# A change to a kernel

A Trainium2 kernel in raw Bass. Each change is traced through the code before it is run; then its result is given, and at the end why.

## The inputs

From the reference program:

~~~python
kernel_name = 'mk_audio_tower_d1_tok_audfeat1024_r4_93ba7c'
~~~

The reference program's inputs, by name, type and shape:

~~~text
x: float32 [32, 375, 256]
L0_tok_conv_w: float32 [256, 256, 2]
L0_tok_conv_b: float32 [256]
L0_tok_ln_gamma: float32 [256]
L0_tok_ln_beta: float32 [256]
L0_attn_W_q: float32 [256, 256]
L0_attn_W_k: float32 [256, 256]
L0_attn_W_v: float32 [256, 256]
L0_attn_W_o: float32 [256, 256]
L0_attn_W_down_kv: float32 [256, 64]
L0_attn_W_up_k: float32 [64, 256]
L0_attn_W_up_v: float32 [64, 256]
L0_ffn_gate_w: float32 [16, 256]
L0_ffn_Wg: float32 [16, 1024, 256]
L0_ffn_Wu: float32 [16, 1024, 256]
L0_ffn_Wd: float32 [16, 256, 1024]
L0_ffn_Sg: float32 [512, 256]
L0_ffn_Su: float32 [512, 256]
L0_ffn_Sd: float32 [256, 512]
~~~

## The kernel

This version passes the check below. Parts that the changes do not touch are left out, as marked.

~~~python
import numpy as np
import concourse.bass as bass
from concourse import mybir
from contextlib import ExitStack
F32, F16, I32 = mybir.dt.float32, mybir.dt.float16, mybir.dt.int32
ALU = mybir.AluOpType
ACT = mybir.ActivationFunctionType
AX = mybir.AxisListType
B, S, D = 32, 188, 256
HT = S // 2
TILES = 2 * B
T = B * S
NH, HD = 16, 16
E, CAP = 16, 2 * T // 16
FF, SF = 4 * D, 2 * D
DL = 64
ROW = D + E
WSCALE = 64.0
HSCALE = 4.0
EPS = 1e-5
RING = 4
CG = 4
CH = T // 8
NJ = CH // HT
SLOT_A, SLOT_B = 24, 32
SLOT_TILES = 6
GROUP = 4
# ... lines 28 to 38 stand in the diff
LEAD = 11
KR = 3 * HD
CW = 3 * 128
# ... lines 42 to 52 stand in the diff
W_SG = W_GATE + 2 * E
W_SU, W_SD = W_SG + 2 * SF, W_SG + 4 * SF
W_ALL = W_SD + 4 * D
class Chain:
    def __init__(self, eng, sem):
        self.eng, self.sem, self.base, self.n = eng, sem, 0, 0
    def link(self, ins):
        self.mark(ins)
        self.wait()
    def mark(self, ins):
        ins.then_inc(self.sem, 1)
        self.n += 1
    def wait(self):
        self.eng.wait_ge(self.sem, self.base + self.n)
    def enter(self, i, per):
        self.start, self.per, self.n = self.base + self.n, per, 0
        self.base = self.start + i * per
    def leave(self, trips):
        assert self.n == self.per, (self.n, self.per)
        self.base, self.n = self.start + trips * self.per, 0
def build(nc, x_t, conv_w, conv_b, gamma, beta, wq, wk_t, wv_t, wo, w_down, w_up_k, w_up_v, gate, s_g, s_u, s_d,
          e_g, e_u, e_d, const, select, blank, value_rows, out):
    xtab = nc.dram_tensor("token_table", (T, ROW), F32)
    sctab = nc.dram_tensor("score_table", (E, T), F32)
# ... lines 77 to 80 left out
    with ctx:
        def sb(name, shape, dt=F32):
            return ctx.enter_context(nc.sbuf_tensor(name, shape, dt))
        def sem(name):
            return ctx.enter_context(nc.semaphore(name))
        PSUM = ctx.enter_context(nc.psum_tensor("psum", [128, 8 * 512], F32))
        bank = [PSUM[:, 512 * i:512 * (i + 1)] for i in range(8)]
        C = sb("constants", [128, C_ALL])
        ident = C[:, C_ID:C_ID + 128]
        H = sb("hidden", [128, TILES, D])
        MV = sb("mean_var", [128, TILES, 2])
        RSTD = sb("rstd", [128, TILES, 1])
        WH = sb("weights_hi", [128, W_ALL], F16)
        WL = sb("weights_lo", [128, W_ALL], F16)
        ARENA = sb("arena", [128, 25000])
        class Place:
            def __init__(self, at=0):
                self.at = at
            def __call__(self, cols, dt=F32):
                words = cols if dt in (F32, I32) else (cols + 1) // 2
                v = ARENA[:, self.at:self.at + words]
                self.at += words
                assert self.at <= 25000, self.at
                return v if dt == F32 else v.bitcast(dt)
        at0 = Place()
        WS = at0(W_ALL)
# ... lines 107 to 123 left out
        at2.at = W_ALL
# ... lines 125 to 128 left out
        XF, QF, KF, VF = at2(2 * S), at2(2 * S), at2(2 * S), at2(2 * D)
# ... lines 130 to 140 left out
        at2.at = max(at2.at, at0.at)
        MT = [at2(S, F16) for _ in range(2)]
        V = [at2(3 * HP * 32) for _ in range(2)]
        at3 = Place()
# ... lines 145 to 173 stand in the diff
        XG = [at6(SLOT_TILES * ROW) for _ in range(2)]
        XGH, XGL = at6(2 * CAP, F16), at6(2 * CAP, F16)
        HEH, HEL = at6(8 * CAP, F16), at6(8 * CAP, F16)
# ... lines 177 to 232 left out
        def conv_groups(eng, body):
# ... lines 234 to 237 left out
                body(2 * i + 1, 1, 2)
            body(B // 2 - 2, 0, 3)
# ... lines 240 to 252 stand in the diff
        sh_out = [sem("sh_out0"), sem("sh_out1")]
# ... lines 254 to 260 stand in the diff
        idx_ready, xg_in, xg_set = sem("idx_ready"), [sem("xg_in0"), sem("xg_in1")], sem("xg_set")
        xgt_done, xgh_ready, xgl_ready = sem("xgt_done"), sem("xgh_ready"), sem("xgl_ready+2")
        egu_done, egel_ready, ehf_ready, ehh_ready, ehl_ready = (
            sem(n) for n in ("egu_done", "egel_ready", "ehf_ready+2", "ehh_ready", "ehl_ready+4"))
# ... lines 265 to 271 left out
        def slot_rows(m):
            return 128 if m < SLOT_TILES - 1 else CAP - 128 * (SLOT_TILES - 1)
        down_bank = (4, 5, 0, 1, 2, 3)
        def tokens(b):
# ... lines 276 to 290 stand in the diff
        @block.sync
        def _(sp):
            sp.dma_start(C[:, :], const).then_inc(const_in, 16)
            for dst, src in ((WKT, wk_t), (WVT, wv_t), (WDN, w_down)):
                sp.dma_start(dst.rearrange("p (c n) -> p c n", c=2), src.rearrange("(c p) n -> p c n", p=128)).then_inc(fold_in, 16)
# ... lines 296 to 298 left out
            for dst, src in ((BIAS, conv_b), (GAM, gamma), (BET, beta)):
                sp.dma_start(dst, src.rearrange("(a n) -> a n", a=1).broadcast_to((128, D))).then_inc(bias_in, 16)
# ... lines 301 to 325 left out
            def rows(dram, c, h2, low):
                return dram[c, low, :, :, :].rearrange("c (a h d) n -> h d (c a) n", h=2, d=HD)[h2]
            def read(blocks, dense, dram, c, lows, par, landed):
                for h2 in range(2):
                    for r in range(3):
# ... lines 331 to 333 left out
                        else:
                            dst = dense[par][p:p + HD, :].rearrange("p (a n) -> p a n", n=S)
# ... lines 336 to 341 left out
            def spread_halves(b, par):
# ... lines 343 to 366 left out
                if valid(c):
# ... lines 368 to 372 left out
                    for g in range(4):
                        sp.dma_start(RD[64 * (g % 2):64 * (g % 2) + 64, g // 2 * S:(g // 2 + 1) * S],
                                     heads[g].unsqueeze(1).broadcast_to((4, HD, S))).then_inc(rd_in, 16)
                write(k_dram, b + 3, KS2, kl_ready, k_out)
# ... lines 377 to 428 stand in the diff
                    hold(sp)
                    load(e, i)
            meet(sp)
        @block.gpsimd
        def _(pool):
# ... lines 434 to 488 left out
            meet(pool)
            def low_hidden(dst, f, hi, ready_in, count, ready):
# ... lines 491 to 519 stand in the diff
                hold(pool)
            def gather(par, m):
                n = slot_rows(m)
                nc.gpsimd.indirect_dma_start(
                    XG[par][0:n, m * ROW:(m + 1) * ROW], None, xtab[:, :],
                    bass.IndirectOffsetOnAxis(ap=IDXG[par][0:n, m:m + 1], axis=0)).then_inc(xg_in[par], 16)
# ... lines 526 to 560 left out
        def _(act):
            def copy(dst, src, scale=1.0):
                return nc.scalar.activation(dst, src, ACT.Copy, scale=scale)
# ... lines 564 to 622 left out
            def values(c, par):
# ... lines 624 to 629 left out
                for t, p0, n, q0, at, h2 in ((0, 0, 128, 0, 0, 0), (1, 64, 64, 0, 0, 1), (2, 0, 64, 64, 0, 1), (1, 0, TAIL, 0, D, 0), (2, 64, TAIL, 0, D, 1)):
                    src = VF[q0:q0 + n, at:at + D].rearrange("p (a h d) -> p a h d", h=2, d=HD)[:, :, h2, :]
                    dst = V[par][p0:p0 + n, :].rearrange("p (t a w) -> p t a w", t=3, w=32)[:, t, :, 0:HD]
# ... lines 633 to 670 left out
                    elif j == 7:
                        high(KS2[:, 0:2 * S], KF, b + 3, kf_ready, kh_ready, k_out)
# ... lines 673 to 678 stand in the diff
                copy(TOKH[:, k, :, at], turned_rows(b)).then_inc(rth_ready, 1)
            high_rows(0)
# ... lines 681 to 717 stand in the diff
                copy(WEH[par][:, c], WST[:, c], WSCALE).then_inc(wh_ready[i], 1)
            def high_tokens(e):
                for i in range(4):
                    act.wait_ge(xgt_done, 4 * e + i + 1)
                    c, t0, n = i % 2, 512 * (i // 2), (512, CAP - 512)[i // 2]
                    copy(XGH[:, c * CAP + t0:c * CAP + t0 + n], bank[6 + c][:, 0:n]).then_inc(xgh_ready, 1)
# ... lines 724 to 744 left out
        def _(dve):
# ... lines 746 to 751 left out
            for c in range(4):
                half = WS[:, W_CONV + 256 * c + 128 * (c % 2):W_CONV + 256 * c + 128 * (c % 2) + 128]
# ... lines 754 to 898 left out
            nc.vector.reciprocal(RSTD[0:HT, :, 0], SD2[0:HT, :]).then_inc(rstd2_done, 1)
            dve.wait_ge(rstd2_done, 1)
            def low_rows(b):
# ... lines 902 to 911 stand in the diff
                nc.vector.tensor_tensor(exps, logits, most.unsqueeze(3).broadcast_to((HT, 4, 4, E)), ALU.subtract).then_inc(lsub_done, 1)
# ... lines 913 to 927 stand in the diff
            find = Chain(dve, search)
            find.mark(nc.vector.tensor_copy(BITI, C[:, C_BIT:C_BIT + 32]))
            find.link(nc.vector.memset(THR, 0))
            def decide(r):
                dve.wait_ge(total_done, r + 1)
                find.link(nc.vector.tensor_scalar(GAIN, bank[7][:, 0:1], float(CAP), C[:, C_BIT + r:C_BIT + r + 1], ALU.is_ge, ALU.mult))
                find.link(nc.vector.tensor_tensor(THR, THR, GAIN, ALU.bitwise_or))
            def count(r):
                if r == 0:
# ... lines 937 to 945 stand in the diff
            def first_of_equal():
                dve.wait_ge(gt_total, 1)
                step.link(nc.vector.tensor_scalar(NEED, bank[6][:, 0:1], -1.0, float(CAP), ALU.mult, ALU.add))
# ... lines 949 to 959 left out
            def whole_slots():
# ... lines 961 to 963 left out
                step.wait()
                step.link(nc.vector.tensor_scalar(SAI[0:HT, :], SLI[0:HT, :], 5, None, ALU.arith_shift_right))
            def parts_of_slots():
# ... lines 967 to 1013 stand in the diff
                    ranks_of_hits()
                if s == done + 5:
                    slots_of_hits()
                if s == done + 6:
# ... lines 1018 to 1047 stand in the diff
                    dst = IDX[32 * i:32 * i + 32, :, :].rearrange("p (q k) m -> p q k m", k=QE)[:, :, ei]
                    nc.vector.tensor_copy(dst, src[:, :, :, i]).then_inc(idx_listed, 1)
            dve.sem_inc(xgl_ready, 2)
            dve.sem_inc(ehf_ready, 2)
            dve.sem_inc(eo_ready, 2)
            def low_expert(e, i, h, par):
                dve.wait_ge(wh_ready[i], 2 * e + h + 1)
                c = slice((2 * i + h) * 1024, (2 * i + h + 1) * 1024)
                nc.vector.scalar_tensor_tensor(WEL[par][:, c], WST[:, c], WSCALE, WEH[par][:, c],
                                               ALU.mult, ALU.subtract).then_inc(wl_ready[i], 1)
            def low_tokens(e, par, steps):
# ... lines 1059 to 1065 left out
                rows = XG[par].rearrange("p (m n) -> p m n", n=ROW)[:, :, bass.ds(D + e, 1)]
# ... lines 1067 to 1092 left out
        def _(pe):
# ... lines 1094 to 1245 left out
                    weigh(b, par, j)
                    job(b, par, j)
# ... lines 1248 to 1260 stand in the diff
                    n = 0
                    for c in range(2):
                        w = slice(w0 + c * SF + m * 128, w0 + c * SF + (m + 1) * 128)
# ... lines 1264 to 1269 stand in the diff
                if i + u == 0:
# ... lines 1271 to 1280 stand in the diff
                    x = slice(c * CHUNK + (2 * i + u) * HT, c * CHUNK + (2 * i + u + 1) * HT)
                    for a, w_ in split3(SHH[k % 2][:, x], SHL[k % 2][:, x], WH[:, w], WL[:, w]):
                        last = mm(bank[4 + i][0:HT, u * D:(u + 1) * D], a, w_, start=n == 0, stop=n == 11)
# ... lines 1284 to 1315 stand in the diff
            for s in range(STEPS):
                k, m = divmod(s, 4)
                if m == 0:
                    pe.wait_ge(rtl_ready, 2 * k + 2)
# ... lines 1320 to 1369 stand in the diff
                    pe.wait_ge(xg_set, 2)
                for i in steps:
# ... lines 1372 to 1378 left out
            def expert(e, par, first, last_):
# ... lines 1380 to 1400 left out
                for m in range(SLOT_TILES):
                    rows = slot_rows(m)
# ... lines 1403 to 1419 left out
def constants():
# ... lines 1421 to 1425 left out
    pos = np.arange(S)
    for t in range(3):
# ... lines 1428 to 1435 stand in the diff
    return c
def score_tables():
# ... lines 1438 to 1469 left out
~~~

## The check

Each version is built for the chip and then run in the instruction-level simulator with its race detector on. The run must end, and the outputs must be finite and agree with the reference within bounds. A version can fail by a data race, a semaphore race, a deadlock, NaN or inf, wrong values, a read of memory that it has not written, or a refusal by the build. The simulator fills memory that was never written with NaN and refuses most reads of bytes that still belong to an earlier tile.

## Change 1, to the kernel above

~~~diff
--- before.py
+++ after.py
@@ -28,11 +28,13 @@
 CHUNK = 2 * S
 KS = T // CHUNK
 STEPS = 4 * KS
-PREP = 15
-WHOLE = 5
+PREP = 8
+XRING = 6
 QUADS = 4
-FIRST = 23
+LOGITS = 8
+FIRST = 17
 ROUNDS = 30
+HOT = FIRST + ROUNDS + 8
 QE = 4
 QC = QE * 64
 HP = NH // 2
@@ -42,11 +44,11 @@
 HS = CW // 2
 TAIL = S - 128
 C_ID, C_ONES, C_LOW, C_DECAY = 0, 128, 256, 384
-C_TOK = C_DECAY + 3 * S
-C_BIT = C_TOK + 64
+C_VAL = C_DECAY + 3 * S
+C_BASE = C_VAL + 8
+C_BIT = C_BASE + 8
 C_EPS = C_BIT + 32
-C_ROW = C_EPS + 1
-C_EPS64 = C_ROW + 1
+C_EPS64 = C_EPS + 1
 C_ALL = C_EPS64 + 1
 W_CONV, W_Q, W_K, W_V, W_O = 0, 1024, 1536, 2048, 2560
 W_GATE = 3072
@@ -145,29 +147,31 @@
         TOKH, TOKL = (at3(2 * T, F16).rearrange("p (k c n) -> p k c n", k=KS, c=2) for _ in range(2))
         prep = at3.at
         XR = [at3(2 * D) for _ in range(RING)]
+        LT, SCT = ([Place(prep + (2 * i + j) * 2 * D)(CHUNK) for j in range(2)] for i in range(2))
         PSC = at3(TILES * E)
-        LT = at3(CHUNK)
-        SCT = [at3(2 * HT) for _ in range(2)]
-        LMAX, LSUM, LINV = at3(E), at3(E), at3(E)
+        SPARE = at3(256)
+        LMAX, LSUM, LINV = ([at3(E) for _ in range(2)] for _ in range(3))
         SD2 = at3(TILES)
-        B16, A16 = (Place(at3.at + i * CH)(8 * 128, F16) for i in range(2))
+        XR += [Place(at3.at + i * 2 * D)(2 * D) for i in range(2)]
+        A16, B16 = (Place(at3.at + i * CH)(8 * 128, F16) for i in range(2))
         SC8, HIT = at3(CH), at3(CH)
         BITI, THR, CAND, GAIN, COUNT = at3(32, I32), at3(1, I32), at3(1, I32), at3(1, I32), at3(1)
         CGT, CEQ, NEED, LASTC, OFF = at3(1), at3(1), at3(1), at3(1), at3(1)
-        I32T, ILOW = (Place(at3.at + i * CHUNK)(E // QE * SLOT_A) for i in range(2))
+        OFFSET = Place(at3.at)(2 * 8 * SLOT_A)
+        I32T = at3(E // QE * SLOT_A)
         SGEL, SHF = [at3(CHUNK) for _ in range(2)], [at3(CHUNK) for _ in range(RING)]
         SHH, SHL = ([at3(4 * CHUNK, F16) for _ in range(2)] for _ in range(2))
         SOUT = [at3(4 * D) for _ in range(2)]
         at5 = Place(prep)
         ONE, EQ, RANK = at5(CH), at5(CH), at5(CH)
-        SLI, TH16 = at5(8 * 128, I32), at5(8 * 128, F16)
+        SLI = at5(8 * 128, I32)
         SAI = Place(prep)(8 * 128, I32)
-        BO = [Place(i * 4096)(SLOT_B * QC, F16) for i in range(2)]
+        BO = [Place(i * T)(SLOT_B * QC, F16) for i in range(2)]
         HW = H[:, :, :].rearrange("p t n -> p (t n)")
-        AO = [HW[:, 9216:9216 + 24 * QC].bitcast(F16), Place(8192)(2 * 24 * QC, F16)]
+        AO = [HW[:, i * 12 * QC:(i + 1) * 12 * QC].bitcast(F16) for i in range(2)]
         IDX = sb("slot_tokens", [128, E, SLOT_TILES], I32)
-        WEH = [HW[:, i * 3072:(i + 1) * 3072].bitcast(F16) for i in range(2)]
-        WEL = [HW[:, 6144 + i * 3072:6144 + (i + 1) * 3072].bitcast(F16) for i in range(2)]
+        WEH = [HW[:, (1 - i) * 6144:(1 - i) * 6144 + 3072].bitcast(F16) for i in range(2)]
+        WEL = [HW[:, (1 - i) * 6144 + 3072:(2 - i) * 6144].bitcast(F16) for i in range(2)]
         EO = [HW[:, 12288 + i * 1536:12288 + (i + 1) * 1536] for i in range(2)]
         at6 = Place()
         WST = Place(25000 - 3 * 2048)(3 * 2048)
@@ -240,13 +244,13 @@
             body(B // 2 - 1, 1, 3)
         def hsplit(ap):
             return ap.rearrange("p (t n) -> p t n", t=2)
-        row_ready, row_out = [sem("row_ready0"), sem("row_ready1")], [sem(f"row_out{i}") for i in range(RING)]
+        row_ready, row_out = [sem("row_ready0"), sem("row_ready1")], [sem(f"row_out{i}") for i in range(XRING)]
         rt_done, rth_ready, rtl_ready = sem("rt_done"), sem("rth_ready"), sem("rtl_ready")
         lg_done, lt_ready, lb_done = sem("lg_done"), sem("lt_ready"), sem("lb_done")
         lmax_done, lsub_done, lexp_done = sem("lmax_done"), sem("lsub_done"), sem("lexp_done")
         lsum_done, score_ready, sct_done, sct_ready = sem("lsum_done"), sem("score_ready"), sem("sct_done"), sem("sct_ready")
         rstd2_in, rstd2_done = sem("sd_of_h1"), sem("rstd_of_h1")
-        score_out, sct_out = sem("score_out"), [sem("sct_out0"), sem("sct_out1")]
+        score_out, sct_out = sem("score_out"), sem("sct_out")
         sc8_in, gu_done, gel_ready, hf_ready, hh_ready, hl_ready = (
             sem(n) for n in ("sc8_in", "gu_done", "gel_ready", "hf_ready", "hh_ready", "hl_ready"))
         down_done, sh_added = sem("down_done"), sem("sh_added")
@@ -254,7 +258,7 @@
         search, count_ready, total_done = sem("search"), sem("count_ready"), sem("total_done")
         slots, gt_total, offs_done, slot_t_done, hot_ready, hot_used, hot_a, hot_row = (
             sem(n) for n in ("slots", "gt_total", "offs_done", "slot_t_done", "hot_ready", "hot_used", "hot_a", "hot_row"))
-        idx_done, idx_listed, ones_ready = sem("idx_done"), sem("idx_listed"), sem("ones_ready")
+        idx_listed, ones_ready = sem("idx_listed"), sem("ones_ready")
         w_in = [sem(f"w_in{i}") for i in range(3)]
         wh_ready = [sem(f"wh_ready{i}") for i in range(3)]
         wl_ready = [sem(f"wl_ready{i}") for i in range(3)]
@@ -276,15 +280,31 @@
             return b // 2, slice(b % 2 * S, b % 2 * S + S)
         def turned_rows(b):
             return bank[6 + b % 2][:, 0:2 * S].rearrange("p (c n) -> p c n", c=2)
+        def on_pool(b):
+            return b % 8 in (1, 3, 6)
+        def rows_ready(eng, b):
+            pooled = on_pool(b)
+            eng.wait_ge(row_ready[pooled], sum(on_pool(a) == pooled for a in range(b + 1)))
         def normal_rows(eng, tensor_scalar, b):
-            if b >= RING:
-                eng.wait_ge(rt_done, b - RING + 1)
-                eng.wait_ge(row_out[b % RING], 16 * (b // RING))
+            if b >= XRING:
+                eng.wait_ge(rt_done, b - XRING + 1)
+                eng.wait_ge(row_out[b % XRING], 32 * (b // XRING))
             for qt in range(2):
                 t = 2 * b + qt
-                last = tensor_scalar(XR[b % RING][0:HT, qt * D:(qt + 1) * D], H[0:HT, t, :], MV[0:HT, t, 0:1],
+                last = tensor_scalar(XR[b % XRING][0:HT, qt * D:(qt + 1) * D], H[0:HT, t, :], MV[0:HT, t, 0:1],
                                      RSTD[0:HT, t, :], ALU.subtract, ALU.mult)
-            last.then_inc(row_ready[b % 2], 1)
+            last.then_inc(row_ready[on_pool(b)], 1)
+        def row_batches(s, pooled):
+            return [b for b in range(XRING + 4 * s, min(XRING + 4 * s + 4, B)) if on_pool(b) == pooled]
+        def turned_batches(s, late):
+            first = 4 * s + 2 + 2 * late
+            return range(first, min(first + 2, B))
+        def in_two(eng, dst, src, landed):
+            for rows in (slice(0, 80), slice(80, HT)):
+                eng.dma_start(dst[rows], src[rows]).then_inc(landed, 16)
+        def row_slots_out(eng, slots_):
+            for i in slots_:
+                eng.wait_ge(row_out[i], 32 * len(range(i, B, XRING)))
         passed = sem("waits_passed")
         def hold(eng):
             eng.sem_inc(passed, 1)
@@ -377,52 +397,51 @@
             batches(sp, spread_halves)
             meet(sp)
             def rows_out(b):
-                sp.wait_ge(row_ready[b % 2], b // 2 + 1)
-                sp.dma_start(xtab[b * S:(b + 1) * S, 0:D].rearrange("(t p) n -> p t n", p=HT),
-                             XR[b % RING][0:HT, :].rearrange("p (t n) -> p t n", t=2)).then_inc(row_out[b % RING], 16)
+                rows_ready(sp, b)
+                in_two(sp, xtab[b * S:(b + 1) * S, 0:D].rearrange("(t p) n -> p t n", p=HT),
+                       XR[b % XRING][0:HT, :].rearrange("p (t n) -> p t n", t=2), row_out[b % XRING])
             def scores_out(q):
                 sp.wait_ge(score_ready, q + 1)
-                sp.dma_start(xtab[q * 16 * HT:(q + 1) * 16 * HT, D:ROW].rearrange("(t p) n -> p t n", p=HT),
-                             PSC[0:HT, q * 16 * E:(q + 1) * 16 * E].rearrange("p (t n) -> p t n", n=E)).then_inc(score_out, 16)
-            def turned_scores_out(q):
-                sp.wait_ge(sct_ready, q + 1)
-                for h in range(2):
-                    sp.dma_start(sctab[:, (2 * q + h) * CH:(2 * q + h + 1) * CH].rearrange("e (t n) -> t e n", n=HT),
-                                 SCT[q % 2][:, h * HT:(h + 1) * HT]).then_inc(sct_out[q % 2], 16)
+                in_two(sp, xtab[q * 16 * HT:(q + 1) * 16 * HT, D:ROW].rearrange("(t p) n -> p t n", p=HT),
+                       PSC[0:HT, q * 16 * E:(q + 1) * 16 * E].rearrange("p (t n) -> p t n", n=E), score_out)
+            def turned_scores_out(q2):
+                sp.wait_ge(sct_ready, q2 + 1)
+                for h in range(4):
+                    sp.dma_start(sctab[:, (4 * q2 + h) * CH:(4 * q2 + h + 1) * CH].rearrange("e (t n) -> t e n", n=HT),
+                                 SCT[q2][:, h * HT:(h + 1) * HT]).then_inc(sct_out, 16)
             def chunk_out(k):
                 sp.wait_ge(sh_added, 2 * k + 2)
-                sp.dma_start(out[k * CHUNK:(k + 1) * CHUNK, :].rearrange("(t p) n -> p t n", p=HT),
-                             SOUT[k % 2][0:HT, :].rearrange("p (t n) -> p t n", t=4)).then_inc(sh_out[k % 2], 16)
-            for b in range(RING):
+                in_two(sp, out[k * CHUNK:(k + 1) * CHUNK, :].rearrange("(t p) n -> p t n", p=HT),
+                       SOUT[k % 2][0:HT, :].rearrange("p (t n) -> p t n", t=4), sh_out[k % 2])
+            for b in range(XRING):
                 rows_out(b)
             for s in range(STEPS):
                 k, m = divmod(s, 4)
-                if RING + 2 * s < B:
-                    rows_out(RING + 2 * s)
-                    rows_out(RING + 2 * s + 1)
-                if m == 2 and 1 <= k <= QUADS:
-                    scores_out(k - 1)
-                if m == 0 and 2 <= k <= QUADS + 1:
-                    turned_scores_out(k - 2)
-                if s == 4 * QUADS + 4:
-                    for par in range(2):
-                        sp.wait_ge(sct_out[par], 32 * QUADS // 2)
+                for b in range(XRING + 4 * s, min(XRING + 4 * s + 4, B)):
+                    rows_out(b)
+                if s == LOGITS + 5:
+                    turned_scores_out(0)
+                if s == LOGITS + 6:
+                    turned_scores_out(1)
+                    sp.wait_ge(sct_out, 64 * 2)
+                    row_slots_out(sp, (4, 5))
                     sp.dma_start(SC8, sctab[:, :].rearrange("e (c n) -> (e c) n", c=8)).then_inc(sc8_in, 16)
-                if m == 3 and 1 <= k <= WHOLE:
-                    chunk_out(k - 1)
-                if m == 2 and k >= WHOLE + 2:
+                    for q in range(QUADS):
+                        scores_out(q)
+                if m == 2 and k >= 2:
                     chunk_out(k - 2)
             for k in range(KS - 2, KS):
                 chunk_out(k)
+            sp.wait_ge(down_done, STEPS)
             def load(e, i):
                 src = (e_g, e_u, e_d)[i]
                 sp.dma_start(WST[:, i * 2048:(i + 1) * 2048], src[e, :, :]).then_inc(w_in[i], 16)
-            sp.wait_ge(down_done, STEPS)
             load(0, 0)
             for par in range(2):
-                sp.wait_ge(sh_out[par], 16 * (KS // 2))
+                sp.wait_ge(sh_out[par], 32 * (KS // 2))
             load(0, 1)
             load(0, 2)
+            sp.wait_ge(xg_in[0], 16 * SLOT_TILES)
             with sp.Fori(1, E) as e:
                 for i in range(3):
                     sp.wait_ge(wl_ready[i], 2 * e)
@@ -491,29 +510,29 @@
                 pool.wait_ge(ready_in, count)
                 nc.gpsimd.tensor_tensor(dst, f, hi, ALU.subtract).then_inc(ready, 1)
             pool.wait_ge(rstd2_done, 1)
-            normal_rows(pool, nc.gpsimd.tensor_scalar, 1)
-            normal_rows(pool, nc.gpsimd.tensor_scalar, 3)
+            for b in range(XRING):
+                if on_pool(b):
+                    normal_rows(pool, nc.gpsimd.tensor_scalar, b)
             for s in range(STEPS):
                 k, m = divmod(s, 4)
-                if RING + 2 * s < B:
-                    normal_rows(pool, nc.gpsimd.tensor_scalar, RING + 2 * s + 1)
+                for b in row_batches(s, True):
+                    normal_rows(pool, nc.gpsimd.tensor_scalar, b)
                 c = slice(m * CHUNK, (m + 1) * CHUNK)
                 low_hidden(SHL[k % 2][:, c], SHF[m], SHH[k % 2][:, c], hh_ready, s + 1, hl_ready)
                 if s == FIRST:
                     pool.wait_ge(rt_done, B)
-                    for i in range(RING):
-                        pool.wait_ge(row_out[i], 16 * (B // RING))
-                    pool.wait_ge(score_out, 16 * QUADS)
-                    for par in range(2):
-                        pool.wait_ge(sct_out[par], 32 * QUADS // 2)
+                    row_slots_out(pool, range(XRING))
+                    pool.wait_ge(score_out, 32 * QUADS)
+                    pool.wait_ge(sct_out, 64 * 2)
                     nc.gpsimd.memset(ONE, 1.0).then_inc(ones_ready, 1)
-            pool.sem_inc(ehl_ready, RING)
-            pool.wait_ge(idx_listed, 16)
+            pool.wait_ge(hot_used, 3)
             for par in range(2):
                 nc.gpsimd.memset(XG[par][96:128, (SLOT_TILES - 1) * ROW:], 0.0).then_inc(xg_set, 1)
             for par in range(2):
-                pool.wait_ge(sh_out[par], 16 * (KS // 2))
+                pool.wait_ge(sh_out[par], 32 * (KS // 2))
+            pool.sem_inc(ehl_ready, RING)
             pool.wait_ge(xg_set, 2)
+            pool.wait_ge(idx_listed, 16)
             def list_slots(place, e, par, count):
                 nc.gpsimd.tensor_copy(place[par], IDX[:, e, :]).then_inc(idx_ready, 1)
                 pool.wait_ge(idx_ready, count)
@@ -673,6 +692,12 @@
             batches(act, batch)
             meet(act)
             nc.scalar.activation(SD2[0:HT, :], MV[0:HT, :, 1], ACT.Sqrt, bias=C[0:HT, C_EPS:C_EPS + 1]).then_inc(rstd2_in, 1)
+            def values_of_slots(q, half):
+                act.wait_ge(hot_a, q + 1)
+                ao = AO[q % 2][0:HT, :].rearrange("p (a j w) -> p a j w", a=SLOT_A, j=NJ)
+                for j in range(4 * half, 4 * half + 4):
+                    last = copy(ao[:, :, j], ao[:, :, j], C[0:HT, C_VAL + j:C_VAL + j + 1])
+                last.then_inc(hot_row, 1)
             def high_rows(b):
                 act.wait_ge(rt_done, b + 1)
                 k, at = tokens(b)
@@ -681,37 +706,43 @@
             high_rows(1)
             for s in range(STEPS):
                 k, m = divmod(s, 4)
+                for b in turned_batches(s, 0):
+                    high_rows(b)
                 act.wait_ge(gu_done, s + 1)
                 if s >= 2:
                     act.wait_ge(hf_ready, s - 1)
                 nc.scalar.activation(SGEL[s % 2], bank[2 * (s % 2)][:, 0:CHUNK], ACT.Gelu, scale=1.0 / WSCALE).then_inc(gel_ready, 1)
-                if s < PREP:
-                    high_rows(2 * s + 2)
-                if m == 1 and 1 <= k <= QUADS:
-                    act.wait_ge(lsub_done, k)
-                    v = PSC[0:HT, (k - 1) * 16 * E:k * 16 * E]
-                    nc.scalar.activation(v, v, ACT.Exp, scale=1.0 / WSCALE).then_inc(lexp_done, 1)
+                if s in (LOGITS + 2, LOGITS + 4):
+                    for q in range(s - LOGITS - 2, s - LOGITS):
+                        act.wait_ge(lsub_done, q + 1)
+                        v = PSC[0:HT, q * 16 * E:(q + 1) * 16 * E]
+                        nc.scalar.activation(v, v, ACT.Exp, scale=1.0 / WSCALE).then_inc(lexp_done, 1)
                 act.wait_ge(hf_ready, s + 1)
                 if m == 0 and k >= 2:
                     act.wait_ge(down_done, 4 * k - 4)
                 copy(SHH[k % 2][:, m * CHUNK:(m + 1) * CHUNK], SHF[m]).then_inc(hh_ready, 1)
-                if s < PREP:
-                    high_rows(2 * s + 3)
-                if m == 3 and 1 <= k <= QUADS:
-                    act.wait_ge(sct_done, k)
-                    if k >= 3:
-                        act.wait_ge(sct_out[(k - 1) % 2], 32 * ((k - 1) // 2))
-                    copy(SCT[(k - 1) % 2], bank[5][:, 0:2 * HT]).then_inc(sct_ready, 1)
-                if m == 3 and k < QUADS:
-                    act.wait_ge(lg_done, k + 1)
-                    if k >= 1:
-                        act.wait_ge(lb_done, k)
-                    copy(LT, bank[4][:, 0:CHUNK]).then_inc(lt_ready, 1)
+                for b in turned_batches(s, 1):
+                    high_rows(b)
+                if s in (LOGITS, LOGITS + 2):
+                    for i in range(2):
+                        q = s - LOGITS + i
+                        act.wait_ge(lg_done, q + 1)
+                        if s == LOGITS:
+                            row_slots_out(act, (i,))
+                        else:
+                            act.wait_ge(lb_done, 2)
+                        copy(LT[i], bank[6 + i][:, 0:CHUNK]).then_inc(lt_ready, 1)
+                if s in (LOGITS + 4, LOGITS + 5):
+                    i = s - LOGITS - 4
+                    act.wait_ge(sct_done, i + 1)
+                    row_slots_out(act, (2 + i,))
+                    copy(SCT[i], bank[6 + i][:, 0:4 * HT]).then_inc(sct_ready, 1)
+                if s in (HOT + 4, HOT + 5):
+                    values_of_slots(0, s - HOT - 4)
             for q in range(E // QE):
-                rows = AO[q % 2][0:HT, SLOT_A * QC:2 * SLOT_A * QC]
-                act.wait_ge(hot_ready, q + 1)
-                copy(rows, rows, C[0:HT, C_ROW:C_ROW + 1]).then_inc(hot_row, 1)
-            act.wait_ge(sh_added, 2 * KS)
+                for half in range(2):
+                    if q > 0:
+                        values_of_slots(q, half)
             def high_weights(e, i, h, par):
                 act.wait_ge(w_in[i], 16 * e + 16)
                 c = slice((2 * i + h) * 1024, (2 * i + h + 1) * 1024)
@@ -902,10 +933,10 @@
                 dve.wait_ge(rth_ready, b + 1)
                 k, at = tokens(b)
                 nc.vector.tensor_tensor(TOKL[:, k, :, at], turned_rows(b), TOKH[:, k, :, at], ALU.subtract).then_inc(rtl_ready, 1)
-            def logits_less_max(q):
+            def logits_less_max(q, i):
                 dve.wait_ge(lb_done, q + 1)
-                logits = bank[5][0:HT, :].rearrange("p (j g w) -> p j g w", j=4, g=4)[:, :, :, 0:E]
-                most = LMAX[0:HT, :].rearrange("p (j g) -> p j g", j=4)
+                logits = bank[6 + i][0:HT, :].rearrange("p (j g w) -> p j g w", j=4, g=4)[:, :, :, 0:E]
+                most = LMAX[q % 2][0:HT, :].rearrange("p (j g) -> p j g", j=4)
                 exps = PSC[0:HT, q * 16 * E:(q + 1) * 16 * E].rearrange("p (g j e) -> p j g e", g=4, j=4)
                 nc.vector.tensor_reduce(most, logits, AX.X, ALU.max).then_inc(lmax_done, 1)
                 dve.wait_ge(lmax_done, q + 1)
@@ -913,15 +944,15 @@
             def scores_of(q):
                 exps = PSC[0:HT, q * 16 * E:(q + 1) * 16 * E].rearrange("p (t n) -> p t n", n=E)
                 dve.wait_ge(lexp_done, q + 1)
-                nc.vector.tensor_reduce(LSUM[0:HT, :], exps, AX.X, ALU.add).then_inc(lsum_done, 1)
+                nc.vector.tensor_reduce(LSUM[q % 2][0:HT, :], exps, AX.X, ALU.add).then_inc(lsum_done, 1)
                 dve.wait_ge(lsum_done, 2 * q + 1)
-                nc.vector.reciprocal(LINV[0:HT, :], LSUM[0:HT, :]).then_inc(lsum_done, 1)
+                nc.vector.reciprocal(LINV[q % 2][0:HT, :], LSUM[q % 2][0:HT, :]).then_inc(lsum_done, 1)
                 dve.wait_ge(lsum_done, 2 * q + 2)
-                nc.vector.tensor_tensor(exps, exps, LINV[0:HT, :].unsqueeze(2).broadcast_to((HT, 16, E)), ALU.mult).then_inc(score_ready, 1)
+                nc.vector.tensor_tensor(exps, exps, LINV[q % 2][0:HT, :].unsqueeze(2).broadcast_to((HT, 16, E)), ALU.mult).then_inc(score_ready, 1)
             def down_out(k, i):
                 dve.wait_ge(down_done, 4 * k + 2 * i + 2)
                 if i == 0 and k >= 2:
-                    dve.wait_ge(sh_out[k % 2], 16 * (k // 2))
+                    dve.wait_ge(sh_out[k % 2], 32 * (k // 2))
                 nc.vector.scalar_tensor_tensor(
                     SOUT[k % 2][0:HT, i * 2 * D:(i + 1) * 2 * D], bank[4 + i][0:HT, :], 1.0 / (WSCALE * HSCALE),
                     H[0:HT, 4 * k + 2 * i:4 * k + 2 * i + 2, :].rearrange("p t n -> p (t n)"), ALU.mult, ALU.add).then_inc(sh_added, 1)
@@ -937,9 +968,35 @@
                     dve.wait_ge(sc8_in, 16)
                 find.link(nc.vector.tensor_tensor(CAND, THR, BITI[:, r:r + 1], ALU.bitwise_or))
                 nc.vector.tensor_scalar(HIT, SC8, CAND.bitcast(F32), None, ALU.is_ge, ALU.add, accum_out=COUNT).then_inc(count_ready, 1)
+            def quarter(v, q):
+                return v[0:HT, :].rearrange("p (j w) -> p j w", j=NJ)[:, :, q * 8 * QE:(q + 1) * 8 * QE]
+            def hot_part(n):
+                q, part = divmod(n, 4)
+                bo = BO[q % 2][0:HT, :].rearrange("p (b j w) -> p b j w", b=SLOT_B, j=NJ)
+                ao = AO[q % 2][0:HT, :].rearrange("p (a j w) -> p a j w", a=SLOT_A, j=NJ)
+                if part == 0 and q >= 2:
+                    dve.wait_ge(hot_used, q - 1)
+                if part < 2:
+                    for b_ in range(16 * part, 16 * part + 16):
+                        nc.vector.tensor_scalar(bo[:, b_], quarter(B16, q), float(b_), None, ALU.is_equal)
+                else:
+                    for a_ in range(12 * (part - 2), 12 * (part - 1)):
+                        last = nc.vector.tensor_scalar(ao[:, a_], quarter(A16, q), float(a_), None, ALU.is_equal)
+                    if part == 3:
+                        last.then_inc(hot_a, 1)
+            def tokens_of_slots(half):
+                dve.wait_ge(hot_used, 2 * half + 2)
+                found = bank[6 + half][:, 0:2 * 8 * SLOT_A].rearrange("p (q c a) -> p q c a", q=2, c=8)
+                offset = OFFSET.rearrange("p (q c a) -> p q c a", q=2, c=8)
+                base = C[:, C_BASE:C_BASE + 8].unsqueeze(2).broadcast_to((128, 8, SLOT_A))
+                for i in range(2):
+                    step.mark(nc.vector.scalar_tensor_tensor(offset[:, i], found[:, i], 0.0, base, ALU.is_gt, ALU.mult))
+                step.wait()
+                step.link(nc.vector.tensor_tensor(offset, offset, found, ALU.add))
+                both = I32T.rearrange("p (q a) -> p q a", q=4)[:, 2 * half:2 * half + 2]
+                step.link(nc.vector.tensor_reduce(both, offset.rearrange("p q c a -> p q a c"), AX.X, ALU.add))
             step = Chain(dve, slots)
             thr = THR.bitcast(F32)
-            tok = C[0:HT, C_TOK:C_TOK + 64].rearrange("p (j c) -> p j c", c=8)
             def above_threshold():
                 step.mark(nc.vector.tensor_scalar(HIT, SC8, thr, None, ALU.is_gt, ALU.add, accum_out=CGT))
                 step.link(nc.vector.tensor_scalar(EQ, SC8, thr, None, ALU.is_equal, ALU.add, accum_out=CEQ))
@@ -967,47 +1024,48 @@
                 step.mark(nc.vector.tensor_copy(A16[0:HT, :], SAI[0:HT, :]))
                 step.link(nc.vector.tensor_scalar(SLI[0:HT, :], SLI[0:HT, :], 31, None, ALU.bitwise_and))
                 step.link(nc.vector.tensor_copy(B16[0:HT, :], SLI[0:HT, :]))
-            normal_rows(dve, nc.vector.tensor_scalar, 0)
-            normal_rows(dve, nc.vector.tensor_scalar, 2)
-            low_rows(0)
-            low_rows(1)
+            for b in range(XRING):
+                if not on_pool(b):
+                    normal_rows(dve, nc.vector.tensor_scalar, b)
+                if b == 2:
+                    low_rows(0)
+                    low_rows(1)
             done = FIRST + ROUNDS
             for s in range(STEPS):
                 k, m = divmod(s, 4)
+                for b in turned_batches(s, 0):
+                    low_rows(b)
                 dve.wait_ge(gel_ready, s + 1)
                 if s >= RING:
                     dve.wait_ge(hl_ready, s - RING + 1)
                 nc.vector.scalar_tensor_tensor(SHF[m], bank[2 * (s % 2) + 1][:, 0:CHUNK], HSCALE / WSCALE, SGEL[s % 2],
                                                ALU.mult, ALU.mult).then_inc(hf_ready, 1)
-                if s < PREP:
-                    low_rows(2 * s + 2)
-                if RING + 2 * s < B:
-                    normal_rows(dve, nc.vector.tensor_scalar, RING + 2 * s)
-                if s < PREP:
-                    low_rows(2 * s + 3)
+                for b in row_batches(s, False)[:1]:
+                    normal_rows(dve, nc.vector.tensor_scalar, b)
+                for b in turned_batches(s, 1):
+                    low_rows(b)
+                for b in row_batches(s, False)[1:]:
+                    normal_rows(dve, nc.vector.tensor_scalar, b)
                 if FIRST < s <= done:
                     decide(s - FIRST - 1)
                 if FIRST <= s < done:
                     count(s - FIRST)
-                if m == 2 and 1 <= k <= WHOLE:
+                if m == 3 and k >= 1:
                     down_out(k - 1, 0)
-                    down_out(k - 1, 1)
-                if m == 3 and k > WHOLE:
-                    down_out(k - 1, 0)
-                if m == 1 and k > WHOLE + 1:
+                if m == 1 and k >= 2:
                     down_out(k - 2, 1)
-                if m == 0 and 1 <= k <= QUADS:
-                    logits_less_max(k - 1)
-                if m == 1 and 1 <= k <= QUADS:
-                    scores_of(k - 1)
+                if s in (LOGITS + 1, LOGITS + 3):
+                    for i in range(2):
+                        logits_less_max(s - LOGITS - 1 + i, i)
+                if s in (LOGITS + 2, LOGITS + 4):
+                    for i in range(2):
+                        scores_of(s - LOGITS - 2 + i)
                 if s == done:
                     dve.wait_ge(ones_ready, 1)
-                    step.mark(nc.vector.tensor_copy(TH16[0:HT, :].rearrange("p (j e c) -> p j e c", e=E, c=8),
-                                                    tok.unsqueeze(2).broadcast_to((HT, NJ, E, 8))))
                 if s == done + 1:
                     above_threshold()
                 if s == done + 2:
-                    step.link(nc.vector.tensor_tensor_scan(RANK, ONE, EQ, 0.0, ALU.mult, ALU.add))
+                    step.mark(nc.vector.tensor_tensor_scan(RANK, ONE, EQ, 0.0, ALU.mult, ALU.add))
                 if s == done + 3:
                     first_of_equal()
                 if s == done + 4:
@@ -1018,30 +1076,17 @@
                     whole_slots()
                 if s == done + 7:
                     parts_of_slots()
+                if s >= HOT:
+                    hot_part(s - HOT)
             down_out(KS - 2, 1)
+            for n in range(STEPS - HOT, STEPS - HOT + 2):
+                hot_part(n)
             down_out(KS - 1, 0)
             down_out(KS - 1, 1)
-            def quarter(v, q):
-                return v[0:HT, :].rearrange("p (j w) -> p j w", j=NJ)[:, :, q * 8 * QE:(q + 1) * 8 * QE]
-            for q in range(E // QE):
-                par = q % 2
-                if q >= 2:
-                    dve.wait_ge(hot_used, q - 1)
-                bo = BO[par][0:HT, :].rearrange("p (b j w) -> p b j w", b=SLOT_B, j=NJ)
-                ao = AO[par][0:HT, :].rearrange("p (h a j w) -> p h a j w", h=2, a=SLOT_A, j=NJ)
-                for b_ in range(SLOT_B):
-                    last = nc.vector.tensor_scalar(bo[:, b_], quarter(B16, q), float(b_), None, ALU.is_equal)
-                for a_ in range(SLOT_A):
-                    last = nc.vector.tensor_scalar(ao[:, 1, a_], quarter(A16, q), float(a_), None, ALU.is_equal)
-                last.then_inc(hot_a, 1)
-                dve.wait_ge(hot_a, q + 1)
-                nc.vector.tensor_tensor(ao[:, 0], ao[:, 1], quarter(TH16, q).unsqueeze(1).broadcast_to((HT, SLOT_A, NJ, 8 * QE)),
-                                        ALU.mult).then_inc(hot_ready, 1)
-            dve.wait_ge(idx_done, 2)
-            found = bank[0][:, 0:E // QE * 2 * SLOT_A].rearrange("p (q h a) -> p q h a", h=2, a=SLOT_A)
-            low_ = ILOW.rearrange("p (q a) -> p q a", a=SLOT_A)
-            step.link(nc.vector.tensor_copy(low_, found[:, :, 1]))
-            step.link(nc.vector.scalar_tensor_tensor(I32T.rearrange("p (q a) -> p q a", a=SLOT_A), found[:, :, 0], float(HT), low_, ALU.mult, ALU.add))
+            for n in range(STEPS - HOT + 2, 4 * E // QE):
+                hot_part(n)
+            for half in range(2):
+                tokens_of_slots(half)
             for ei in range(QE):
                 src = I32T[32 * ei:32 * ei + SLOT_B, :].rearrange("p (q m i) -> p q m i", m=SLOT_TILES, i=4)
                 for i in range(4):
@@ -1248,13 +1293,13 @@
             batches(pe, batch)
             meet(pe)
             def turn_rows(b):
-                pe.wait_ge(row_ready[b % 2], b // 2 + 1)
+                rows_ready(pe, b)
                 if b >= 2:
                     pe.wait_ge(rtl_ready, b - 1)
                 for c in range(2):
                     for qt in range(2):
                         last = nc.tensor.transpose(bank[6 + b % 2][:, c * S + qt * HT:c * S + (qt + 1) * HT],
-                                                   XR[b % RING][0:HT, qt * D + c * 128:qt * D + (c + 1) * 128], ident[0:HT, 0:HT])
+                                                   XR[b % XRING][0:HT, qt * D + c * 128:qt * D + (c + 1) * 128], ident[0:HT, 0:HT])
                 last.then_inc(rt_done, 1)
             def gate_up(k, m):
                 for i, w0 in enumerate((W_SG, W_SU)):
@@ -1264,6 +1309,9 @@
                         for w_, a in split3(WH[:, w], WL[:, w], TOKH[:, k, c, :], TOKL[:, k, c, :]):
                             last = mm(bank[2 * (m % 2) + i][:, 0:CHUNK], w_, a, start=n == 0, stop=n == 5)
                             n += 1
+                    if i == 0:
+                        for b in turned_batches(4 * k + m, 0):
+                            turn_rows(b)
                 last.then_inc(gu_done, 1)
             def down(n_):
                 k, i, u = n_ // 4, n_ // 2 % 2, n_ % 2
@@ -1271,10 +1319,6 @@
                     pe.wait_ge(hl_ready, 4 * k + 4)
                 if u == 0 and k >= 1:
                     pe.wait_ge(sh_added, 2 * k + i - 1)
-                if u == 0 and i == 1 and k < QUADS:
-                    pe.wait_ge(lsub_done, k + 1)
-                if u == 0 and i == 1 and k == QUADS:
-                    pe.wait_ge(sct_ready, QUADS)
                 n = 0
                 for c in range(4):
                     w = slice(W_SD + c * D, W_SD + (c + 1) * D)
@@ -1284,32 +1328,40 @@
                         n += 1
                 last.then_inc(down_done, 1)
             def turned_logits(q):
-                pe.wait_ge(rtl_ready, 8 * q + 8)
-                if q >= 1:
-                    pe.wait_ge(sh_added, 2 * q - 1)
+                pe.wait_ge(rtl_ready, B)
+                pe.wait_ge(lsub_done, q // 2 * 2)
                 n = 0
                 for c in range(2):
                     w = slice(W_GATE + c * E, W_GATE + c * E + 32)
                     for low_w, low_x in ((False, False), (True, False), (False, True)):
                         for g in range(4):
-                            last = mm(bank[4][32 * g:32 * g + 32, 0:CHUNK], (WL if low_w else WH)[:, w],
+                            last = mm(bank[6 + q % 2][32 * g:32 * g + 32, 0:CHUNK], (WL if low_w else WH)[:, w],
                                       (TOKL if low_x else TOKH)[:, 4 * q + g, c, :], start=n == 0, stop=n == 5)
                         n += 1
                 last.then_inc(lg_done, 1)
             def logits_back(q):
                 pe.wait_ge(lt_ready, q + 1)
-                if q >= 1:
-                    pe.wait_ge(sct_ready, q)
                 for j in range(4):
-                    last = nc.tensor.transpose(bank[5][0:HT, j * 128:(j + 1) * 128], LT[:, j * HT:(j + 1) * HT], ident)
+                    last = nc.tensor.transpose(bank[6 + q % 2][0:HT, j * 128:(j + 1) * 128], LT[q % 2][:, j * HT:(j + 1) * HT], ident)
                 last.then_inc(lb_done, 1)
-            def turn_scores(q):
-                pe.wait_ge(score_ready, q + 1)
-                pe.wait_ge(sh_added, 2 * q + 2)
-                for h in range(2):
-                    at = (2 * q + h) * 8 * E
-                    last = nc.tensor.transpose(bank[5][:, h * HT:(h + 1) * HT], PSC[0:HT, at:at + 8 * E], ident[0:HT, 0:HT])
+            def turn_scores(i):
+                pe.wait_ge(score_ready, 2 * i + 2)
+                for h in range(4):
+                    at = (4 * i + h) * 8 * E
+                    last = nc.tensor.transpose(bank[6 + i][:, h * HT:(h + 1) * HT], PSC[0:HT, at:at + 8 * E], ident[0:HT, 0:HT])
                 last.then_inc(sct_done, 1)
+            def hot_quarter(q):
+                pe.wait_ge(hot_row, 2 * q + 2)
+                bo = BO[q % 2][0:HT, :].rearrange("p (b w) -> p b w", b=SLOT_B)
+                ao = AO[q % 2][0:HT, :].rearrange("p (a w) -> p a w", a=SLOT_A)
+                for c in range(8):
+                    to = slice(q % 2 * 8 * SLOT_A + c * SLOT_A, q % 2 * 8 * SLOT_A + (c + 1) * SLOT_A)
+                    for j in range(NJ):
+                        for ei in range(QE):
+                            col = j * 8 * QE + ei * 8 + c
+                            last = mm(bank[6 + q // 2][32 * ei:32 * ei + 32, to], bo[:, :, col], ao[:, :, col],
+                                      start=j == 0, stop=j == NJ - 1)
+                last.then_inc(hot_used, 1)
             turn_rows(0)
             turn_rows(1)
             done = FIRST + ROUNDS
@@ -1320,50 +1372,39 @@
                 if s >= 2:
                     pe.wait_ge(hf_ready, s - 1)
                 gate_up(k, m)
-                if s < PREP:
-                    turn_rows(2 * s + 2)
-                    turn_rows(2 * s + 3)
-                if m == 0 and 1 <= k <= QUADS:
-                    logits_back(k - 1)
-                if m == 3 and 1 <= k <= QUADS:
-                    turn_scores(k - 1)
-                if m == 3 and k < QUADS:
-                    turned_logits(k)
-                if m == 1 and 1 <= k <= WHOLE:
-                    for i in range(4):
-                        down(4 * k - 4 + i)
-                if s >= 4 * WHOLE + 5:
+                for b in turned_batches(s, 1):
+                    turn_rows(b)
+                if s in (LOGITS, LOGITS + 2):
+                    for i in range(2):
+                        turned_logits(s - LOGITS + i)
+                if s in (LOGITS + 1, LOGITS + 3):
+                    for i in range(2):
+                        logits_back(s - LOGITS - 1 + i)
+                if s in (LOGITS + 4, LOGITS + 5):
+                    turn_scores(s - LOGITS - 4)
+                if s >= 5:
                     down(s - 5)
                 if FIRST < s <= done:
                     pe.wait_ge(count_ready, s - FIRST)
                     mm(bank[7][:, 0:1], C[:, C_ONES:C_ONES + 128], COUNT, start=True, stop=True).then_inc(total_done, 1)
                 if s == done + 2:
-                    pe.wait_ge(slots, 3)
+                    pe.wait_ge(slots, 2)
                     mm(bank[6][:, 0:1], C[:, C_ONES:C_ONES + 128], CGT, start=True, stop=True)
                     mm(bank[6][:, 1:2], C[:, C_LOW:C_LOW + 128], CEQ, start=True, stop=True).then_inc(gt_total, 1)
                 if s == done + 5:
-                    pe.wait_ge(slots, 10)
+                    pe.wait_ge(slots, 9)
                     mm(bank[7][:, 0:1], C[:, C_LOW:C_LOW + 128], LASTC, start=True, stop=True).then_inc(offs_done, 1)
                 if s == done + 6:
-                    pe.wait_ge(slots, 13)
+                    pe.wait_ge(slots, 12)
                     for j in range(NJ):
                         last = nc.tensor.transpose(bank[6 + j // 4][0:HT, (j % 4) * 128:(j % 4 + 1) * 128], RANK[:, j * HT:(j + 1) * HT], ident)
                     last.then_inc(slot_t_done, 1)
+                if s == HOT + 7:
+                    hot_quarter(0)
             for n_ in range(STEPS - 5, STEPS):
                 down(n_)
-            for q in range(E // QE):
-                par = q % 2
-                pe.wait_ge(hot_row, q + 1)
-                bo = BO[par][0:HT, :].rearrange("p (b w) -> p b w", b=SLOT_B)
-                ao = AO[par][0:HT, :].rearrange("p (ha w) -> p ha w", ha=2 * SLOT_A)
-                for j in range(NJ):
-                    for c in range(8):
-                        for ei in range(QE):
-                            col = j * 8 * QE + ei * 8 + c
-                            last = mm(bank[0][32 * ei:32 * ei + 32, q * 2 * SLOT_A:(q + 1) * 2 * SLOT_A], bo[:, :, col], ao[:, :, col],
-                                      start=j + c == 0, stop=j + c == NJ + 6)
-                last.then_inc(hot_used, 1)
-            pe.drain().then_inc(idx_done, 2)
+            for q in range(1, E // QE):
+                hot_quarter(q)
             def token_transposes(e, par, steps):
                 if 0 in steps:
                     pe.wait_ge(xg_in[par], 48 * e + 96 - 48 * par)
@@ -1428,8 +1469,8 @@
         at = t * 128 + p
         decay = np.exp(-0.01 * np.abs(at[:, None] % HS - pos[None])) / 16 / WSCALE ** 2
         c[:, C_DECAY + t * S:C_DECAY + (t + 1) * S] = np.where(at[:, None] % HS < S, decay, 0.0)
-    c[:, C_TOK:C_TOK + 64] = (np.arange(8)[None] * NJ + np.arange(NJ)[:, None]).reshape(64)
-    c[:, C_ROW] = p
+    c[:, C_VAL:C_VAL + 8] = p[:, None] + 1 + HT * np.arange(NJ)[None]
+    c[:, C_BASE:C_BASE + 8] = CH * np.arange(8)[None] - 1
     c[:, C_BIT:C_BIT + 32] = 2.0 ** np.maximum(29 - np.arange(32), 0)
     c[:, C_EPS] = EPS
     c[:, C_EPS64] = EPS * WSCALE ** 2
~~~

### Trace

1. Hunks in order.
- Constants: PREP 8, XRING 6, LOGITS 8, FIRST 17, HOT 55. C_VAL and C_BASE replace C_TOK and C_ROW.
- Arena: LT/SCT overlay XR 0-3; XR 4-5 lie over SC8/HIT; A16 and B16 swap; OFFSET is new, I32T moves, BO moves, AO/WEH/WEL move inside H.
- Semaphores: six row_out, one sct_out; idx_done goes.
- Helpers: on_pool, rows_ready, row_batches, turned_batches, in_two (32 per transfer), row_slots_out.
- SP: output order and counts. Pool: row shares, waits on hot_used.
- ACT: slot values, LT/SCT copies in banks 6/7, loss of the sh_added wait.
- DVE: logits in banks 6/7, hot_part, tokens_of_slots, new down_out schedule.
- PE: row turns inside gate_up, logits, scores and hot_quarter in banks 6/7.
- Constant table filled for C_VAL and C_BASE.

2. Row ring. Pool owns b%8 in (1,3,6). Batch 6 (Pool) waits for rt_done 1 and row_out[0] 32; batch 7 (DVE) for rt_done 2; batch 12 for rt_done 7 and row_out[0] 64. SP posts 2×16 per batch, so 32*(b//6) is the full count. At s=0 PE turns 2,3 between gate and up, then 4,5; ACT and DVE take 2,3 before their gu_done and gel_ready waits. At s=7 the early range is 30,31 and the late one is empty. `pe.wait_ge(rtl_ready, b - 1)` protects the bank of batch b-2. No cycle appears.

3. Down path. PE runs down(s-5): down_done is 2 after s=6, and DVE at s=7 needs 2; it is 4 after s=8, and DVE at s=9 needs 4. down(4) at s=9 needs sh_added 1 and down(6) at s=11 needs 2, both posted by then. SOUT: down_out(2,0) at s=15 needs sh_out[0] 32, from chunk_out(0) at SP s=10. This closes.

4. LT and SCT. LT[i] at s=8 waits for all the slot's row DMAs; ACT has already met rt_done 32 in high_rows(31). The second pair waits for lb_done 2. SCT waits for slots 2 and 3. SC8 overlaps XR 4 and part of XR 5, and SP waits with `row_slots_out(sp, (4, 5))`. RANK overlaps PSC, and Pool waits for score_out 128 and sct_out 128 before ones_ready. These close.

5. Banks 6 and 7 for logits. At PE s=8, q=0,1 go to banks 6,7 after rtl_ready 32. At s=9 logits_back(0,1) follows lt_ready. At s=10 q=2,3 wait for `lsub_done, q // 2 * 2` = 2, posted by DVE at s=9. At s=11 logits_back(2) transposes into bank 6, read by DVE in logits_less_max(2) at its s=11.

6. Does turn_scores(0) wait for that read? At PE s=12 it writes `bank[6 + i]`, i=0, so bank 6, after only `pe.wait_ge(score_ready, 2 * i + 2)` = 2. scores_of(0) and scores_of(1) post those two at DVE s=10. logits_less_max(2), with a tensor_reduce and a subtract both reading bank 6, comes later in the DVE stream, at s=11.

7. Other waits PE meets up to that point. The step-12 wait is hf_ready 11, posted at DVE s=10; the twelfth hf_ready comes at s=11, still ahead of the logits reads. rtl_ready is complete. down(7) follows turn_scores and has u=1; down(6) at s=11 asked for sh_added 2, posted at DVE s=9. lt_ready 3 and 4 come from ACT s=10, which predates lb_done 3. gate_up's other waits concern row turns, none at s=12. None of these PE waits is for lsub_done 3. The removed lines `pe.wait_ge(lsub_done, k + 1)` and `sh_added, 2 * q + 2` went with the old layout. So the PE write of bank 6 in partitions 0-127 is unordered with DVE's reads of its partitions 0-93. The Trainium skill's PSUM page makes two engines on one bank and quadrant a collision, and asks for a semaphore guard by bank. A whole gate_up lies between them in time, but that is no ordering.

8. turn_scores(1) at s=13: score_ready 4 comes from DVE s=12, after both reads of logits 3. Bank 7 is ordered.

9. Search and slots. TH16's mark is removed, so 3→2, 10→9 and 13→12 agree. BO[0] covers 0-4096, inside TOKH chunks 0-10; gate_up(10) ends at s=43, and hot_part(0) at s=55 follows gel_ready. BO[1] lies likewise in TOKL. AO covers H tiles 0-23, last read by down_out(5,1) at s=29. hot_part(3) at s=58 feeds ACT at s=59,60, then hot_quarter(0) at s=62; hot_part(8) at s=63 waits for hot_used 1. No cycle.

10. hot_quarter accumulates each c over j before starting the next c, so first_mm of a later group clears only bits of finished sums in its bank and quadrant. Values are at most 752, exact in fp16. C_VAL + C_BASE gives CH*c + HT*j + p, the right token.

11. OFFSET against I32T. `OFFSET = Place(at3.at)(2 * 8 * SLOT_A)` does not advance at3, and `I32T = at3(...)` starts at the same word. By the sum 12032 + 2048 + 1024 + 256 + 96 + 64 + 1504 + 41, both start at 17065; OFFSET is 384 words, I32T 96. Is that only scratch reuse? tokens_of_slots(0) reduces into I32T words 0-47. tokens_of_slots(1) then writes OFFSET words 0-383, over those 48, and reduces only into words 48-95. The IDX copies come after both halves. Experts in quarters 0 and 1 therefore get single-chunk partial entries of quarter 2, not their own tokens. The values are finite and in table range, but the selection is wrong.

12. Weights. WEH[0]/WEL[0] occupy H words 6144-12287, last read by down_out(11,1) at s=53. SP's load(0,0) waits for down_done 64, whose last downs waited for sh_added 29 and 30, which covers those reads despite ACT's removed sh_added wait. load(0,1) touches SOUT[0], and SP waits for sh_out 256 on each side first.

13. Two faults stand. The bank 6 race at PE s=12 against DVE s=11 is met early, and its missing order holds on every schedule. The I32T overwrite comes after the loop and would give a wrong selection if the run got that far. A detector working from ordering should report the race first; if it looked only at actual overlap in time, the wrong selection would be the fault left. The forecast is a data race.

Verdict before the run: it fails with a data race (chance of passing: 3 in 100).

### Result

The version failed with a data race.

~~~text
PsumBankConflict: PSUM bank conflict (core 0): DVE READ(psum) and the earlier PE WRITE(psum) both use PSUM bank 6, partitions 0-31, and nothing orders them: the earlier instruction is PE instruction #6442 and engine DVE is only synchronized with PE instructions through #6410.
Prior Instruction I-8794 :  PE Matmult out=[dt.float32@psum_set+3354:[[4096, 128], [1, 94]]] in=[dt.float32@constants_set:[[998, 94], [1, 94]], dt.float32@arena_set+14464:[[25000, 94], [1, 128]]] start_tensor_calc=True stop_tensor_calc=True is_transpose=True tile_size=(128, 128) tile_position=(0, 0)  update:S[sct_done]++1
Current Instruction I-5010 : DVE TensorReduce wait:S[lb_done]>=3 out=[dt.float32@arena_set+15360:[[25000, 94], [1, 16]]] in=[dt.float32@psum_set+3072:[[4096, 94], [32, 16], [1, 16]]] op=AluOpType.max axis=AxisListType.X  update:S[lmax_done]++1
~~~

## Trying a fix

Steps 6 and 7 found it: the PE transpose posting `sct_done` is turn_scores(0); the DVE TensorReduce waiting for `lb_done` 3 is logits_less_max(2), both on bank 6. `turn_scores` needs `lsub_done` i + 3. Step 11's `OFFSET`/`I32T` overlap is mended as well.

~~~diff
--- before.py
+++ after.py
@@ -158,6 +158,6 @@
         BITI, THR, CAND, GAIN, COUNT = at3(32, I32), at3(1, I32), at3(1, I32), at3(1, I32), at3(1)
         CGT, CEQ, NEED, LASTC, OFF = at3(1), at3(1), at3(1), at3(1), at3(1)
+        I32T = at3(E // QE * SLOT_A)
         OFFSET = Place(at3.at)(2 * 8 * SLOT_A)
-        I32T = at3(E // QE * SLOT_A)
         SGEL, SHF = [at3(CHUNK) for _ in range(2)], [at3(CHUNK) for _ in range(RING)]
         SHH, SHL = ([at3(4 * CHUNK, F16) for _ in range(2)] for _ in range(2))
@@ -1347,4 +1347,5 @@
             def turn_scores(i):
                 pe.wait_ge(score_ready, 2 * i + 2)
+                pe.wait_ge(lsub_done, i + 3)
                 for h in range(4):
                     at = (4 * i + h) * 8 * E
~~~

`lsub_done` 3 and 4 come from DVE at s=11, which needs only PE's s=11 work, so no cycle forms. `I32T` now ends before `OFFSET`; the arena total is unchanged. `OFFSET` reaches 8 words into `SGEL[1]`, whose last use precedes `hot_used` 2 through the final downs. What remains is a fault in the later slot phases or in left-out expert code that the early race hid; a pass is more likely than not. Chance of passing: 77 in 100.

The patched version passed the check.

The run confirms the patched version passes in the simulator; it was not run on a chip. The added wait cures the race. For i=1 it adds nothing, since `score_ready` 4 already follows `lsub_done` 4. "needs only PE's s=11 work" is false beyond PE: DVE at s=11 also waits for `gel_ready` 12 and `hl_ready` 8, and no cycle forms. The `I32T` hunk was not tested alone, so it is not proven.

## Why change 1 failed

A PSUM bank passed from one stage to the next needs its new writer ordered after the last read of the old contents, on top of the wait for its own input. The Trainium skill's PSUM page asks for a guard by bank × quadrant, since an overlap raises a collision error and gives wrong data. Before the change, `turn_scores(q)` waited for `score_ready` q + 1, which `scores_of(q)` posts after the reads of bank 5 in `logits_less_max(q)`, and for `sh_added` 2q + 2, which covered the later read of bank 5 in `down_out(q, 1)`. A chip is exposed to the collision, and to scores overwriting unread logits if PE gets ahead.

The second fault's rule: a place laid over another must not be rewritten while results of an earlier round in it are still to be read. `OFFSET` is written in each half, and `I32T` is read after both.

The trace in hindsight. The forecast was right. Step 6 decided it by finding that `score_ready` 2 precedes `logits_less_max(2)`; step 7 excluded the other waits. One remark in step 7 is false: "A whole gate_up lies between them in time". That gate_up separates `logits_back(2)` from `turn_scores(0)` on PE and does not bound DVE's reads; the message calls the PE write the earlier access.

Step 11's second fault recounts correctly: both places start at 17065, 384 words against 96. The first run stopped before it, and the patched version lacks it, since `I32T` now comes before `OFFSET`. Its wrong selection was never run. Step 9's counts 9 and 12 rest partly on left-out lines.

To carry over. When PSUM work moves to a bank shared by successive stages, check that each new writer is ordered after the last read of the bank's previous contents, directly or through other waits, and not only after its own input. A count met by an earlier pair (here `score_ready` 2) does not cover the next pair's reads.
